# A change to a kernel

A Trainium2 kernel in Tile for eight cores. Each change is traced through the code before it is run; then its result is given, and at the end why.

## The reference

~~~python
import numpy as np
import jax
import jax.numpy as jnp
def _softmax(x, axis=-1):
    return jax.nn.softmax(x, axis=axis)
def _gelu(x):
    return jax.nn.gelu(x, approximate=True)
def _silu(x):
    return jax.nn.silu(x)
def _sigmoid(x):
    return jax.nn.sigmoid(x)
def _layernorm(x, axis=-1, eps=1e-05):
    m = jnp.mean(x, axis=axis, keepdims=True)
    v = jnp.var(x, axis=axis, keepdims=True)
    return (x - m) / jnp.sqrt(v + eps)
def _scatter_add(tgt, idx, src, axis=0):
    return tgt.at[idx].add(src)
def _segment_sum(src, seg, n):
    return jax.ops.segment_sum(src, seg, n)
kernel_name = 'mk_sandwich_d1_jaxref_r2_826f98'
def setup_float32(seed: int=0):
    np.random.seed(seed)
    _w = jnp.asarray
    def _L0_attn_setup():
        import math
        import jax, jax.numpy as jnp
        import numpy as np
        N_HEAD = 16
        STEP_DIM = 4
        def _make_mask(T):
            m = jnp.tril(jnp.ones((T, T), dtype=jnp.float32))
            cols = jnp.arange(T)
            keep_col = cols % STEP_DIM != STEP_DIM - 1
            return m * keep_col[None, :].astype(jnp.float32)
        key = jax.random.key(0)
        ks = jax.random.split(key, 9)
        B, T, C = (2, 1024, 512)
        s = 1.0 / math.sqrt(C)
        return {'x': jax.random.normal(ks[0], (B, T, C), dtype=jnp.float32), 'Wq': jax.random.normal(ks[1], (C, C), dtype=jnp.float32) * s, 'bq': jnp.zeros((C,), dtype=jnp.float32), 'Wk': jax.random.normal(ks[2], (C, C), dtype=jnp.float32) * s, 'bk': jnp.zeros((C,), dtype=jnp.float32), 'Wv': jax.random.normal(ks[3], (C, C), dtype=jnp.float32) * s, 'bv': jnp.zeros((C,), dtype=jnp.float32), 'Wp': jax.random.normal(ks[4], (C, C), dtype=jnp.float32) * s, 'bp': jnp.zeros((C,), dtype=jnp.float32)}
    _L0_attn_in = _L0_attn_setup()
    def _L0_ffn_setup():
        import jax, jax.numpy as jnp
        import numpy as np
        NUM_OPS, B, T, D = (8, 8, 256, 512)
        key = jax.random.key(0)
        k1, k2, k3, k4 = jax.random.split(key, 4)
        x = jax.random.normal(k1, (B, T, D), dtype=jnp.float32)
        W = jax.random.normal(k2, (NUM_OPS, D, D), dtype=jnp.float32) * 0.02
        b = jnp.zeros((NUM_OPS, D), dtype=jnp.float32)
        logits = 0.001 * jax.random.normal(k3, (NUM_OPS,), dtype=jnp.float32)
        u = jax.random.uniform(k4, (NUM_OPS,), dtype=jnp.float32, minval=1e-06, maxval=1.0 - 1e-06)
        return {'x': x, 'W': W, 'b': b, 'logits': logits, 'u': u}
    _L0_ffn_in = _L0_ffn_setup()
    _d = {'L0_attn_x': _L0_attn_in['x'], 'L0_attn_Wq': _L0_attn_in['Wq'], 'L0_attn_bq': _L0_attn_in['bq'], 'L0_attn_Wk': _L0_attn_in['Wk'], 'L0_attn_bk': _L0_attn_in['bk'], 'L0_attn_Wv': _L0_attn_in['Wv'], 'L0_attn_bv': _L0_attn_in['bv'], 'L0_attn_Wp': _L0_attn_in['Wp'], 'L0_attn_bp': _L0_attn_in['bp'], 'L0_ffn_W': _L0_ffn_in['W'], 'L0_ffn_b': _L0_ffn_in['b'], 'L0_ffn_logits': _L0_ffn_in['logits'], 'L0_ffn_u': _L0_ffn_in['u']}
    _x0 = _d['L0_attn_x']
    _d['L0_attn_x'] = jax.random.normal(jax.random.fold_in(jax.random.key(0), 1), (4, 2048, 512), dtype=_x0.dtype)
    del _x0
    return _d
def reference_float32(L0_attn_x, L0_attn_Wq, L0_attn_bq, L0_attn_Wk, L0_attn_bk, L0_attn_Wv, L0_attn_bv, L0_attn_Wp, L0_attn_bp, L0_ffn_W, L0_ffn_b, L0_ffn_logits, L0_ffn_u):
    def _L0_attn_ref(x, Wq, bq, Wk, bk, Wv, bv, Wp, bp):
        import math
        import jax, jax.numpy as jnp
        import numpy as np
        N_HEAD = 16
        STEP_DIM = 4
        def _make_mask(T):
            m = jnp.tril(jnp.ones((T, T), dtype=jnp.float32))
            cols = jnp.arange(T)
            keep_col = cols % STEP_DIM != STEP_DIM - 1
            return m * keep_col[None, :].astype(jnp.float32)
        B, T, C = x.shape
        H = N_HEAD
        D = C // H
        def heads(y):
            return y.reshape(B, T, H, D).transpose(0, 2, 1, 3)
        q = heads(x @ Wq + bq)
        k = heads(x @ Wk + bk)
        v = heads(x @ Wv + bv)
        att = jnp.einsum('bhtd,bhsd->bhts', q, k) * (1.0 / math.sqrt(D))
        mask = _make_mask(T)
        att = jnp.where(mask[None, None, :, :] == 0, -jnp.inf, att)
        att = jax.nn.softmax(att, axis=-1)
        y = jnp.einsum('bhts,bhsd->bhtd', att, v)
        y = y.transpose(0, 2, 1, 3).reshape(B, T, C)
        return y @ Wp + bp
    def _L0_ffn_ref(x, W, b, logits, u):
        import jax, jax.numpy as jnp
        import numpy as np
        NUM_OPS, B, T, D = (8, 8, 256, 512)
        gumbel = -jnp.log(-jnp.log(u))
        idx = jnp.argmax(jax.nn.log_softmax(logits) + gumbel)
        out = jnp.einsum('btd,de->bte', x, W[idx]) + b[idx]
        return out
    x = L0_attn_x
    x = x + _layernorm(_L0_attn_ref(_layernorm(x, axis=-1), L0_attn_Wq, L0_attn_bq, L0_attn_Wk, L0_attn_bk, L0_attn_Wv, L0_attn_bv, L0_attn_Wp, L0_attn_bp), axis=-1)
    x = x + _layernorm(_L0_ffn_ref(_layernorm(x, axis=-1), L0_ffn_W, L0_ffn_b, L0_ffn_logits, L0_ffn_u), axis=-1)
    return x
_drawn_inputs = setup_float32
def setup_float32(seed=0):
    import zlib
    import numpy as np
    out = dict(_drawn_inputs(seed))
    spreads = {'L0_attn_bq': (0.0, 0.1),
     'L0_attn_bk': (0.0, 0.1),
     'L0_attn_bv': (0.0, 0.1),
     'L0_attn_bp': (0.0, 0.1),
     'L0_ffn_b': (0.0, 0.1)}
    factors = {}
    for name, (base, spread) in spreads.items():
        noise = np.random.default_rng([zlib.crc32(name.encode()), seed]).standard_normal(out[name].shape)
        drawn = base * np.exp(spread * noise) if base else spread * noise
        out[name] = jnp.asarray(drawn.astype(out[name].dtype))
    for name, factor in factors.items():
        out[name] = (out[name] * factor).astype(out[name].dtype)
    return out
def setup_inputs():
    return {k: jnp.asarray(v).astype(jnp.bfloat16) for k, v in setup_float32(0).items()}
def reference(**inputs):
    out = reference_float32(**{k: v.astype(jnp.float32) for k, v in inputs.items()})
    return jax.tree.map(lambda v: v.astype(jnp.bfloat16), out)
~~~

## The kernel

This version passes the check below.

~~~python
import numpy as np
import concourse.bass as bass
import concourse.tile as tile
from concourse import mybir
from concourse.libnrt import PhysicalAddress, get_dma_mask_from_physical, logical_to_physical_core_id
BF = mybir.dt.bfloat16
F32 = mybir.dt.float32
ACT = mybir.ActivationFunctionType
OP = mybir.AluOpType
PSUM = bass.MemoryType.PSUM
NCORE = 8
D = 512
NH = 16
HD = 32
NCH = 4
CU = 64
QC = 256
KC = 384
EPS = 1e-5
SCALE = 1.0 / float(np.sqrt(HD))
DIAG = [(0, 256), (84, 172), (168, 88)]
BAND = 88
NP = 8
LAG = 2
def input_shard_spec():
    return {"L0_attn_x": (("core_a", "core_b"), None, None)}
def _key_time(p, i, key):
    j, w = divmod(key, 128)
    own = w // 64 == i
    u, r = divmod(64 * j + w % 64, 3)
    return 8 * u + 4 * (p if own else 1 - p) + r
def _mask_table():
    out = np.zeros((2, 128, 2, 3, BAND), np.float32)
    for p in range(2):
        for i in range(2):
            for j in range(3):
                for k in range(128):
                    t_key = _key_time(p, i, 128 * j + k)
                    for q in range(BAND):
                        uq, r = divmod(DIAG[j][0] + q, 4)
                        out[p, k, i, j, q] = float(t_key <= 8 * uq + 4 * p + r)
    return out
def _row_order():
    out = np.zeros((128, 128), np.float32)
    for u in range(32):
        for r in range(4):
            out[4 * u + r, 64 * (r % 2) + 32 * (r // 2) + u] = 1.0
    return out
def kernel(tc, ins, outs):
    nc = tc.nc
    x, out = ins["L0_attn_x"], outs[0]
    pid = nc.partition_id()
    par = pid % 2
    mask_dram = nc.inline_tensor(_mask_table().reshape(2, 128, 6 * BAND), name="causal_masks")
    perm_dram = nc.inline_tensor(_row_order(), name="row_order")
    ident_dram = nc.inline_tensor(np.eye(128, dtype=np.float32), name="ident128")
    ctx = []
    def pool(name, bufs=1, space=None):
        cm = tc.tile_pool(name=name, bufs=bufs, space=space) if space else tc.tile_pool(name=name, bufs=bufs)
        p = cm.__enter__()
        ctx.append(cm)
        return p
    const = pool("const")
    big = pool("big")
    work = pool("work", 2)
    xpool = pool("xpool", 5)
    xnpool = pool("xnpool", 8)
    small = pool("small", 6)
    ppool = pool("ppool", NP)
    ps_s = pool("ps_s", 3, PSUM)
    ps_pv = pool("ps_pv", 1, PSUM)
    ps_m = pool("ps_m", 1, PSUM)
    xo_d = x[0].rearrange("(c u h s k) d -> h c s u (k d)", c=NCH, u=CU, h=2, s=2, k=2)
    x_own = [big.tile([128, 2, D], BF, name=f"x_own{c}") for c in range(NCH)]
    def load_own(c, eng):
        for s in range(2):
            eng.dma_start(
                out=x_own[c][64 * s : 64 * s + 64].rearrange("p k d -> p (k d)"),
                in_=xo_d[bass.ds(par, 1), c, s].rearrange("o u e -> (o u) e"),
            )
    w_sb = {}
    def load_w(n, eng):
        w_sb[n] = const.tile([128, 4, D], BF, name=f"w_{n}")
        eng.dma_start(out=w_sb[n][:], in_=ins[f"L0_attn_W{n}"].rearrange("(a p) e -> p a e", p=128))
    ident_f = const.tile([128, 128], F32, name="ident_f")
    ident = const.tile([128, 128], BF, name="ident")
    perm = const.tile([128, 128], BF, name="perm")
    masks = const.tile([128, 2, 3, BAND], BF, name="masks")
    bq = const.tile([128, 4], BF, name="bq")
    bk = const.tile([128, 4], BF, name="bk")
    bvc = const.tile([128, 4], BF, name="bvc")
    bp = const.tile([128, D], BF, name="bp")
    bpr = const.tile([1, D], BF, name="bpr")
    nc.vector.memset(bp[:], 0.0)
    def load_half(c, s, eng):
        eng.dma_start(
            out=x_own[c][64 * s : 64 * s + 64].rearrange("p k d -> p (k d)"),
            in_=xo_d[bass.ds(par, 1), c, s].rearrange("o u e -> (o u) e"),
        )
    load_half(0, 0, nc.sync)
    load_half(0, 1, nc.scalar)
    nc.gpsimd.dma_start(out=ident[:], in_=ident_dram[:, :])
    load_half(1, 0, nc.scalar)
    load_w("k", nc.sync)
    nc.scalar.preload_act_table_set("natural_log_exp_and_others")
    load_half(1, 1, nc.sync)
    with nc.allow_non_contiguous_dma("bias columns"):
        nc.sync.dma_start(out=bk[:], in_=ins["L0_attn_bk"].rearrange("(a p) -> p a", p=128))
        load_w("v", nc.sync)
        load_w("q", nc.sync)
        nc.sync.dma_start(out=bq[:], in_=ins["L0_attn_bq"].rearrange("(a p) -> p a", p=128))
        for c in (2, 3):
            load_own(c, nc.sync)
        load_w("p", nc.sync)
        nc.sync.dma_start(out=bvc[:], in_=ins["L0_attn_bv"].rearrange("(a p) -> p a", p=128))
    nc.sync.dma_start(out=bpr[:], in_=ins["L0_attn_bp"][:].unsqueeze(0))
    lg = small.tile([1, 8], BF, name="lg")
    uu = small.tile([1, 8], BF, name="uu")
    nc.gpsimd.dma_start(out=masks[:].rearrange("p i j q -> p (i j q)"), in_=mask_dram[bass.ds(par, 1)].rearrange("o p e -> (o p) e"))
    nc.gpsimd.dma_start(out=lg[:], in_=ins["L0_ffn_logits"][:].unsqueeze(0))
    nc.gpsimd.dma_start(out=uu[:], in_=ins["L0_ffn_u"][:].unsqueeze(0))
    nc.gpsimd.dma_start(out=perm[:], in_=perm_dram[:, :])
    epst = const.tile([128, 1], F32, name="epst")
    nc.vector.memset(epst[:], EPS)
    w_f = const.tile([128, 4, D], BF, name="w_f")
    b_f = const.tile([128, D], BF, name="b_f")
    bfr = const.tile([1, D], BF, name="bfr")
    row0 = const.tile([128, 128], BF, name="row0")
    nc.vector.memset(row0[:], 0.0)
    nc.vector.memset(row0[0:1, :], 1.0)
    nc.vector.memset(b_f[:], 0.0)
    sel = {n: const.tile([1, 8], F32, name=f"sel_{n}") for n in ("l1", "l2", "sh", "ex", "sc0", "score", "m8")}
    sel1 = {n: const.tile([1, 1], F32, name=f"sel_{n}") for n in ("mx", "se", "lse")}
    i8 = const.tile([1, 8], mybir.dt.uint32, name="i8")
    i8i = const.tile([1, 8], mybir.dt.int32, name="i8i")
    def select_a():
        nc.scalar.activation(sel["l1"][:], uu[:], ACT.Ln)
        nc.scalar.activation(sel["l2"][:], sel["l1"][:], ACT.Ln, scale=-1.0)
        nc.vector.reduce_max(sel1["mx"][:], lg[:], axis=mybir.AxisListType.X)
        nc.vector.tensor_scalar(sel["sh"][:], lg[:], sel1["mx"][:], None, OP.subtract)
    def select_b():
        nc.scalar.activation(sel["ex"][:], sel["sh"][:], ACT.Exp, accum_out=sel1["se"][:])
        nc.scalar.activation(sel1["lse"][:], sel1["se"][:], ACT.Ln)
    def select_c():
        nc.vector.tensor_scalar(sel["sc0"][:], sel["sh"][:], sel1["lse"][:], None, OP.subtract)
        nc.vector.tensor_tensor(sel["score"][:], sel["sc0"][:], sel["l2"][:], OP.subtract)
        nc.vector.max_with_indices(sel["m8"][:], i8[:], sel["score"][:])
        nc.vector.tensor_copy(i8i[:], i8[:])
        _, vals = nc.values_load_multi_w_load_instructions(i8i[0:1, 0:1], engines=[mybir.EngineType.SP], min_val=0, max_val=7, skip_runtime_bounds_check_because="an index of the eight scores")
        idx = vals[0]
        nc.sync.dma_start(out=w_f[:], in_=ins["L0_ffn_W"][bass.ds(idx, 1)].rearrange("o (a p) e -> p (o a) e", p=128))
        nc.sync.dma_start(out=bfr[:], in_=ins["L0_ffn_b"][bass.ds(idx, 1)])
    def value_bias(ptile):
        for a in range(4):
            nc.tensor.matmul(ptile[0:1, :], bvc[:, a : a + 1], w_sb["p"][:, a], start=a == 0, stop=a == 3)
        nc.vector.tensor_tensor(bpr[:], ptile[0:1, :], bpr[:], OP.add)
    def center(w, row, brow, a):
        v = w[:, a] if a < 4 else brow[:]
        n = 128 if a < 4 else 1
        st = small.tile([128, 6], F32, name="st")
        mv = small.tile([128, 2], F32, name="mvc")
        nc.vector.bn_stats(st[0:n], v)
        nc.vector.bn_aggr(mv[0:n], st[0:n])
        nc.vector.tensor_scalar(v if a < 4 else row[0:1, :], v, mv[0:n, 0:1], None, OP.subtract)
    pow_c = const.tile([128, 4], F32, name="pow_c")
    nc.gpsimd.memset(pow_c[:], -0.5)
    def rstd_of(mv, n, on_act):
        r = small.tile([128, n], F32, name="rs%d" % n)
        if on_act:
            l = small.tile([128, n], F32, name="rl%d" % n)
            nc.scalar.activation(l[:], mv[:, :, 1], ACT.Ln, bias=epst[:])
            nc.scalar.activation(r[:], l[:], ACT.Exp, scale=-0.5)
        else:
            e = small.tile([128, n], F32, name="re%d" % n)
            nc.gpsimd.tensor_scalar(e[:], mv[:, :, 1], EPS, None, OP.add)
            nc.gpsimd.tensor_tensor(r[:], e[:], pow_c[:, 0:n], OP.pow)
        return r
    def stats(mv, i, v):
        st = small.tile([128, 6], F32, name="st")
        nc.vector.bn_stats(st[:], v)
        nc.vector.bn_aggr(mv[:, i], st[:])
    NB = NCH // 2
    xTo = [big.tile([128, 4, 3 * CU], BF, name=f"xTo{c}") for c in range(NCH)]
    xTd = [big.tile([128, 4, CU], BF, name=f"xTd{c}") for c in range(NCH)]
    QTC = [[big.tile([128, QC], BF, name=f"QT{c}_{g}") for g in range(4)] for c in range(NCH)]
    KTC = [big.tile([128, 12, 2, 64], BF, name=f"KT{c}") for c in range(NCH)]
    KS = [big.tile([128, 12 * 64], BF, name=f"KS{c}") for c in range(NCH)]
    KR = [big.tile([128, 12 * 64], BF, name=f"KR{c}") for c in range(NCH)]
    VB = [big.tile([128, 2, 3, NH, HD + 1], BF, name=f"V{b}") for b in range(NB)]
    yT = [big.tile([128, 4, QC], BF, name=f"yT{c}") for c in range(NCH)]
    def KT(c, g, j):
        return KTC[c][:, 3 * g + j].rearrange("p h w -> p (h w)")
    def place_keys(c, half, src):
        nc.vector.tensor_copy(KTC[c][:, :, half], src.rearrange("p (t w) -> p t w", w=64))
    def QT(c, g):
        return QTC[c][g][:]
    def V(c, j):
        return VB[c // 2][:, c % 2, j]
    Y = [big.tile([128, 2, 4, 4 * HD], BF, name=f"Y{c % 2}") for c in range(2)]
    pd = [[[big.tile([128, 2, 512], BF, name=f"pd{t}_{i}_{k}") for k in range(2)] for i in range(2)] for t in range(2)]
    recs = big.tile([128, 16, 8], F32, name="recs")
    for b in range(NB):
        nc.gpsimd.memset(VB[b][:, :, :, :, HD : HD + 1], 1.0)
    for i in range(2):
        for k in range(2):
            nc.gpsimd.memset(pd[0][i][k][:, :, 0 : DIAG[1][0]], 0.0)
            nc.gpsimd.memset(pd[1][i][k][:, :, 128 : DIAG[2][0]], 0.0)
    yT = [big.tile([128, 4, QC], BF, name=f"yT{c}") for c in range(NCH)]
    def copy_on(eng, dst, src):
        if eng == "act":
            nc.scalar.copy(dst, src)
        else:
            nc.vector.tensor_copy(dst, src)
    def transpose_to(xns, dests, ptile, engs):
        for i, xn in enumerate(xns):
            ptb = ptile[:].bitcast(BF)[:, D * i : D * i + D].rearrange("p (a r) -> p a r", a=4)
            for a in range(4):
                nc.tensor.transpose(ptb[:, a], xn[:, 128 * a : 128 * a + 128], ident[:])
        for i, ds in enumerate(dests):
            ptb = ptile[:].bitcast(BF)[:, D * i : D * i + D].rearrange("p (a r) -> p a r", a=4)
            for k, ((lo, n), dst) in enumerate(ds):
                src = ptb[:, :, lo : lo + n]
                if len(dst.shape) == 4:
                    src = src.rearrange("p a (s u) -> p a s u", s=dst.shape[2])
                copy_on(engs[(i + k) % len(engs)], dst, src)
    def mps_pro():
        t = ps_s.tile([128, 2, 512], F32, name="S")
        return t[:, 0]
    def mps_small():
        t = ps_m.tile([128, 512], F32, name="M")
        return t[:]
    def ln_dests(b):
        jobs = []
        for i in range(2):
            kv = xTo[2 * b + i][:].rearrange("p a (u r) -> p a r u", r=3)
            jobs.append((x_own[2 * b + i][:, 0], [((0, 128), kv[:, :, 0:3:2])]))
            jobs.append((x_own[2 * b + i][:, 1], [((0, 64), kv[:, :, 1]), ((64, 64), xTd[2 * b + i][:])]))
        return jobs
    class Rows:
        def __init__(self, b, lo, hi, on_act, mps, engs):
            self.part = ln_dests(b)[lo:hi]
            self.on_act, self.mps, self.engs = on_act, mps, engs
        def stats(self):
            n = len(self.part)
            self.mv = small.tile([128, n, 2], F32, name="mvx%d" % n)
            for i in range(n):
                stats(self.mv, i, self.part[i][0])
            self.rstd = rstd_of(self.mv, n, self.on_act)
        def norm(self):
            self.xns = []
            for i, (v, _) in enumerate(self.part):
                xn = xnpool.tile([128, D], BF, name="xn")
                nc.vector.tensor_scalar(xn[:], v, self.mv[:, i, 0:1], self.rstd[:, i : i + 1], OP.subtract, OP.mult)
                self.xns.append(xn)
        def turn(self):
            transpose_to(self.xns, [d for _, d in self.part], self.mps(), self.engs)
    def evict_bias(dst, src, bias, on_act):
        if on_act:
            nc.scalar.activation(dst, src, ACT.Identity, bias=bias)
        else:
            nc.vector.tensor_tensor(dst, src, bias.to_broadcast(dst.shape), OP.add)
    def keys_of(c, g, mps, on_act=False):
        cols = slice(128 * g, 128 * g + 128)
        pk = mps()
        for a in range(4):
            nc.tensor.matmul(pk[:, 0 : 3 * CU], w_sb["k"][:, a, cols], xTo[c][:, a], start=a == 0, stop=a == 3)
        evict_bias(KS[c][:, 192 * g : 192 * g + 192], pk[:, 0 : 3 * CU], bk[:, g : g + 1], on_act)
    def queries_of(c, g, mps, on_act=False):
        cols = slice(128 * g, 128 * g + 128)
        pq = mps()
        pq4 = pq[:, 0:QC].rearrange("p (u r) -> p u r", r=4)
        for a in range(4):
            nc.tensor.matmul(pq4[:, :, 0:3], w_sb["q"][:, a, cols], xTo[c][:, a].rearrange("p (u r) -> p u r", r=3), start=a == 0, stop=a == 3, skip_group_check=True)
            nc.tensor.matmul(pq4[:, :, 3], w_sb["q"][:, a, cols], xTd[c][:, a], start=False, stop=a == 3, skip_group_check=True)
        evict_bias(QTC[c][g][:], pq[:, 0:QC], bq[:, g : g + 1], on_act)
    def vals_of(b, j, mps, engs):
        pv = mps()
        for a in range(4):
            for i in range(2):
                nc.tensor.matmul(
                    pv[64 * i : 64 * i + 64, 0:D], xTo[2 * b + i][:, a, 64 * j : 64 * j + 64], w_sb["v"][:, a],
                    start=a == 0, stop=a == 3, skip_group_check=True)
        for i in range(2):
            rows = slice(64 * i, 64 * i + 64)
            copy_on(engs[i], VB[b][rows, i, j, :, 0:HD], pv[rows, 0:D].rearrange("p (h d) -> p h d", h=NH))
    def quad_steps(c):
        full = [(kc, j, 0) for kc in range(c) for j in range(3)]
        steps = [[(c, 1, DIAG[1][0]), (c, 0, 0)], [(c, 2, DIAG[2][0])] + full[:1]]
        full = full[1:]
        while full:
            steps.append(full[:2])
            full = full[2:]
        return steps
    turn = [0, 0]
    def scores(c, g, step):
        st = [ps_s.tile([128, 2, 512], F32, name="S") for _ in range(2)]
        for i, (kc, j, q0) in enumerate(step):
            for h in range(4):
                rows = slice(32 * h, 32 * h + 32)
                nc.tensor.matmul(
                    st[h // 2][:, h % 2, QC * i + q0 : QC * i + QC], KT(kc, g, j)[rows], QT(c, g)[rows, q0:QC],
                    start=True, stop=True, skip_group_check=True,
                )
        lo, hi = step[0][2], QC * len(step)
        if lo:
            t = 0 if step[0][1] == 1 else 1
            pts = pd[t][turn[t] % 2]
            turn[t] += 1
        else:
            pts = [ppool.tile([128, 2, 512], BF, name="P") for _ in range(2)]
        for k in range(2):
            nc.scalar.activation(pts[k][:, :, lo:hi], st[k][:, :, lo:hi], ACT.Exp, scale=SCALE)
        for k in range(2):
            for i, (kc, j, q0) in enumerate(step):
                if kc == c:
                    o = QC * i + q0
                    nc.gpsimd.tensor_tensor(
                        pts[k][:, :, o : o + BAND], pts[k][:, :, o : o + BAND],
                        masks[:, c % 2, j].unsqueeze(1).to_broadcast([128, 2, BAND]), OP.mult,
                    )
        return pts
    def values(g, step, pts, acc, first, last):
        for i, (kc, j, q0) in enumerate(step):
            for h in range(4):
                for b in range(q0 // 128, 2):
                    nc.tensor.matmul(
                        acc[:, b, h], pts[h // 2][:, h % 2, QC * i + 128 * b : QC * i + 128 * b + 128], V(kc, j)[:, 4 * g + h],
                        start=first and i == 0 and h == 0 and b == 0, stop=last and i == len(step) - 1, skip_group_check=True,
                    )
    def normalise(c, g, acc):
        rec = recs[:, 4 * c + g].rearrange("p (b h) -> p b h", b=2)
        nc.vector.reciprocal(rec, acc[:, :, :, HD])
        nc.vector.tensor_tensor(
            Y[c % 2][:, :, g].rearrange("p b (h d) -> p b h d", h=4), acc[:, :, :, 0:HD],
            rec.unsqueeze(3).to_broadcast([128, 2, 4, HD]), OP.mult)
    def turn_group(c, g, ptile):
        p2 = ptile[:, 0:QC].rearrange("p (b r) -> p b r", b=2)
        for b in range(2):
            nc.tensor.matmul(p2[:, b], Y[c % 2][:, b, g], perm[:], start=True, stop=True, skip_group_check=True)
        nc.vector.tensor_copy(
            yT[c][:, g].rearrange("p (z b u) -> p b z u", z=4, b=2), p2.rearrange("p b (z u) -> p b z u", z=4))
    def turn_y(c, b, ptile, eng="dve"):
        p4 = ptile.rearrange("p (g r) -> p g r", g=4)
        for g in range(4):
            nc.tensor.matmul(p4[:, g], Y[c % 2][:, b, g], perm[:], start=True, stop=True, skip_group_check=True)
        copy_on(
            eng, yT[c][:].rearrange("p g (z u) -> p g z u", z=4)[:, :, :, 32 * b : 32 * b + 32],
            p4.rearrange("p g (z u) -> p g z u", z=4))
    o_sb = x_own
    junk = work.tile([128, D], BF, name="junk")
    class Tail:
        def __init__(self, c, k, on_act):
            self.c, self.k, self.on_act = c, k, on_act
        def rest(self, v):
            mv = small.tile([128, 1, 2], F32, name="mvt")
            stats(mv, 0, v)
            return mv, rstd_of(mv, 1, self.on_act)
        def take(self, p):
            if not self.on_act:
                t = xpool.tile([128, D], F32, name="t")
                self.t = t[:]
                nc.vector.tensor_copy(self.t, p)
                _, self.rstd = self.rest(self.t)
                return
            self.t = p
            sq = small.tile([128, 1], F32, name="sq")
            r = small.tile([128, 1], F32, name="rl1")
            self.rstd = small.tile([128, 1], F32, name="rs1")
            nc.scalar.activation(junk[:], p, ACT.Square, accum_out=sq[:])
            nc.scalar.activation(r[:], sq[:], ACT.Ln, bias=epst[:], scale=1.0 / D)
            nc.scalar.activation(self.rstd[:], r[:], ACT.Exp, scale=-0.5)
        def proj(self):
            c, k = self.c, self.k
            y4 = yT[c][:].rearrange("p g (k e) -> p g k e", k=2)
            pp = mps_pro() if self.on_act else mps_small()
            nc.tensor.matmul(pp, row0[:], bp[:], start=True, stop=False)
            if self.on_act:
                self.pp = pp
                for g in range(3):
                    nc.tensor.matmul(pp, y4[:, g, k], w_sb["p"][:, g], start=False, stop=False)
                return
            for g in range(4):
                nc.tensor.matmul(pp, y4[:, g, k], w_sb["p"][:, g], start=False, stop=g == 3)
            self.take(pp)
        def proj_last(self):
            y4 = yT[self.c][:].rearrange("p g (k e) -> p g k e", k=2)
            nc.tensor.matmul(self.pp, y4[:, 3, self.k], w_sb["p"][:, 3], start=False, stop=True)
            self.take(self.pp)
        def add(self):
            self.x1 = x1 = xpool.tile([128, D], F32, name="x1")
            nc.vector.scalar_tensor_tensor(x1[:], self.t, self.rstd[:], x_own[self.c][:, self.k], OP.mult, OP.add)
            self.mv, self.rstd = self.rest(x1[:])
        def norm(self):
            self.xn = xn = xnpool.tile([128, D], BF, name="xn")
            nc.vector.tensor_scalar(xn[:], self.x1[:], self.mv[:, 0, 0:1], self.rstd[:], OP.subtract, OP.mult)
        def turn(self):
            self.xnT = work.tile([128, 4, 128], BF, name="xnT")
            transpose_to([self.xn], [[((0, 128), self.xnT[:])]], mps_pro() if self.on_act else mps_small(), ["act" if self.on_act else "dve"])
        def ffn(self):
            pf = mps_pro() if self.on_act else mps_small()
            nc.tensor.matmul(pf, row0[:], b_f[:], start=True, stop=False)
            for a in range(4):
                nc.tensor.matmul(pf, self.xnT[:, a], w_f[:, a], start=False, stop=a == 3)
            self.take(pf)
        def out(self):
            nc.vector.scalar_tensor_tensor(o_sb[self.c][:, self.k], self.t, self.rstd[:], self.x1[:], OP.mult, OP.add)
    recv = [nc.dram_tensor(f"recv{c}", [NCORE // 2, CU, 2, 2, 2 * D], BF) for c in range(NCH)]
    out_v = out.rearrange("b (c u h s k) d -> c b u h s (k d)", c=NCH, u=CU, h=2, s=2, k=2)
    with tc.collective(replica_groups=[list(range(8))], shared_outs=[r[:, :, :, :, :] for r in recv] + [t[:] for t in KR + VB], sems=NCH + 1 + NCH + NB) as cc:
        def partner(arm):
            rank = arm.logical % 8
            phys = logical_to_physical_core_id(arm.logical - rank + (rank ^ 1), arm.node_id_4, trn_type="TRN2")
            return PhysicalAddress.from_phys(phys), get_dma_mask_from_physical(arm.pa.phys, phys), get_dma_mask_from_physical(phys, arm.pa.phys)
        def k_sem(c):
            return cc.sems[NCH + 1 + c]
        def v_sem(b):
            return cc.sems[NCH + 1 + NCH + b]
        def send_keys(c):
            for arm in tc.SwitchCoreId([mybir.EngineType.Pool], n=512):
                pa, m, _ = partner(arm)
                cc.remote_dma(KR[c][:], KS[c][:], remote_sem=k_sem(c), pid=pa.pnc, routing_id=pa.rid, dma_engine_mask=m)
            place_keys(c, c % 2, KS[c][:])
        def send_values(b):
            for arm in tc.SwitchCoreId([mybir.EngineType.Pool], n=512):
                pa, m, _ = partner(arm)
                for i in range(2):
                    mine, there = slice(64 * i, 64 * i + 64), slice(64 - 64 * i, 128 - 64 * i)
                    cc.remote_dma(VB[b][there, i], VB[b][mine, i], remote_sem=v_sem(b), pid=pa.pnc, routing_id=pa.rid, dma_engine_mask=m)
        def wait_keys(c):
            for arm in tc.SwitchCoreId([mybir.EngineType.Pool], n=512):
                _, _, m = partner(arm)
                cc.wait_entry_barrier(synchronizes=[])
                cc.wait_inc(k_sem(c), m.bit_count(), acquire=[KR[c][:]])
            place_keys(c, 1 - c % 2, KR[c][:])
        def wait_values(b):
            for arm in tc.SwitchCoreId([mybir.EngineType.Pool], n=512):
                _, _, m = partner(arm)
                cc.wait_entry_barrier(synchronizes=[])
                cc.wait_inc(v_sem(b), 2 * m.bit_count(), acquire=[VB[b][:]])
        def send(c, ks=slice(0, 2), sem=None):
            sem = cc.sems[c if sem is None else sem]
            lo, hi = ks.start * D, ks.stop * D
            for arm in tc.SwitchCoreId([mybir.EngineType.Pool], n=512):
                rank = arm.logical % 8
                base = arm.logical - rank
                node = arm.node_id_4
                dst = logical_to_physical_core_id(base, node, trn_type="TRN2")
                pa = PhysicalAddress.from_phys(dst)
                if rank != 0:
                    m = get_dma_mask_from_physical(arm.pa.phys, dst)
                    for s in range(2):
                        cc.remote_dma(
                            recv[c][rank // 2, :, rank % 2, s, lo:hi],
                            o_sb[c][64 * s : 64 * s + 64, ks].rearrange("p k d -> p (k d)"),
                            remote_sem=sem, pid=pa.pnc, routing_id=pa.rid, dma_engine_mask=m,
                        )
        def receive(c, ks=slice(0, 2), sem=None):
            sem = cc.sems[c if sem is None else sem]
            lo, hi = ks.start * D, ks.stop * D
            for arm in tc.SwitchCoreId([mybir.EngineType.Pool], n=512):
                rank = arm.logical % 8
                base = arm.logical - rank
                node = arm.node_id_4
                dst = logical_to_physical_core_id(base, node, trn_type="TRN2")
                if rank == 0:
                    cc.wait_entry_barrier(synchronizes=[])
                    total = 0
                    for r in range(1, NCORE):
                        src = logical_to_physical_core_id(base + r, node, trn_type="TRN2")
                        total += 2 * get_dma_mask_from_physical(src, dst).bit_count()
                    cc.wait_inc(sem, total, acquire=[recv[c][:, :, :, :, lo:hi]])
        def store(c, ks=slice(0, 2), own=True):
            lo, hi = ks.start * D, ks.stop * D
            if own:
                for s in range(2):
                    nc.sync.dma_start(
                        out=recv[c][0, :, 0, s, lo:hi], in_=o_sb[c][64 * s : 64 * s + 64, ks].rearrange("p k d -> p (k d)"))
                return
            for arm in tc.SwitchCoreId([mybir.EngineType.SP], n=512):
                if arm.logical % 8:
                    continue
                if hi - lo == 2 * D:
                    nc.sync.dma_start(
                        out=out_v[c].rearrange("b u h s e -> b (u h s e)"),
                        in_=recv[c][:, :, :, :, :].rearrange("b u h s e -> b (u h s e)"))
                else:
                    for b in range(2):
                        nc.sync.dma_start(
                            out=out_v[c][2 * b : 2 * b + 2, :, :, :, lo:hi].rearrange("b u h s e -> b (u h s) e"),
                            in_=recv[c][2 * b : 2 * b + 2, :, :, :, lo:hi].rearrange("b u h s e -> b (u h s) e"))
        def mps_alt():
            alt[0] += 1
            return mps_small() if alt[0] % 2 else mps_pro()
        alt = [0]
        def K(c, g):
            return lambda: keys_of(c, g, [mps_pro, mps_alt, mps_small, mps_small][c], c == 0 and g % 2 == 0)
        def Q(c, g):
            early = c == 0 or (c == 1 and g == 0)
            return lambda: queries_of(c, g, mps_pro if c == 0 and g == 0 else mps_alt if c < 2 else mps_small, early)
        def VV(b, j):
            return lambda: vals_of(b, j, mps_small if b or j == 0 else mps_pro, ("dve", "dve") if b else ("dve", "act"))
        def YT(c, b):
            return lambda: turn_y(c, b, mps_small())
        def CW(a):
            return lambda: center(w_sb["p"], bp, bpr, a)
        def CF(a):
            return lambda: center(w_f, b_f, bfr, a)
        R0 = [Rows(0, i, i + 1, True, mps_pro, ["act"]) for i in range(4)]
        R1 = [Rows(1, lo, lo + 2, True, mps_small, ["dve"]) for lo in (0, 2)]
        T = [[Tail(c, k, c == 3) for k in range(2)] for c in range(NCH)]
        def SD(c):
            def f():
                send(c)
                store(c)
            return f
        def RV(c):
            def f():
                receive(c)
                store(c, own=False)
            return f
        def TG(g):
            return lambda: turn_group(3, g, mps_small())
        def SK(c):
            return lambda: send_keys(c)
        beside = {
            0: [
                [Q(0, 1), K(1, 0), select_a],
                [K(1, 1), lambda: wait_values(0)],
                [Q(0, 2), K(1, 2), select_b],
                [K(1, 3), SK(1)],
                [Q(0, 3), R1[0].stats, select_c],
                [Q(1, 0), R1[0].norm],
                [R1[0].turn],
                [Q(1, 1), lambda: wait_keys(1)],
            ],
            1: [
                [K(2, 0), R1[1].stats],
                [K(2, 1), R1[1].norm],
                [Q(1, 2), R1[1].turn],
                [K(2, 2), lambda: value_bias(mps_small())],
                [K(2, 3), CW(0)],
                [Q(1, 3), SK(2), CW(1)],
                [VV(1, 0), CW(2)],
                [VV(1, 1), CW(3)],
                [VV(1, 2), lambda: send_values(1), CW(4)],
                [Q(2, 0), CF(0)],
                [YT(0, 0), CF(1), lambda: wait_keys(2)],
                [YT(0, 1), CF(2), lambda: wait_values(1)],
            ],
            2: [
                [CF(3)],
                [T[0][0].proj],
                [Q(2, 1), T[0][0].add, CF(4)],
                [T[0][1].proj, T[0][0].norm],
                [T[0][1].add],
                [YT(1, 0), T[0][1].norm],
                [Q(2, 2)],
                [T[0][0].turn],
                [YT(1, 1)],
                [T[0][0].ffn],
                [Q(2, 3), T[0][0].out],
                [T[0][1].turn],
                [K(3, 0)],
                [T[0][1].ffn],
                [K(3, 1), T[0][1].out, SD(0)],
                [K(3, 2)],
                [K(3, 3), SK(3)],
                [T[1][0].proj],
                [Q(3, 0), T[1][0].add],
                [T[1][1].proj, T[1][0].norm, lambda: wait_keys(3)],
            ],
            3: [
                [T[1][1].add],
                [T[1][1].norm],
                [Q(3, 1)],
                [T[1][0].turn, RV(0)],
                [T[1][0].ffn],
                [T[1][1].turn, T[1][0].out],
                [YT(2, 0)],
                [YT(2, 1)],
                [Q(3, 2)],
                [T[1][1].ffn],
                [T[2][0].proj, T[1][1].out, SD(1)],
                [T[2][1].proj, T[2][0].add],
                [T[2][0].norm, T[2][1].add],
                [Q(3, 3), T[2][1].norm],
                [T[2][0].turn],
                [T[2][1].turn],
                [T[2][0].ffn],
                [T[2][1].ffn, T[2][0].out],
                [TG(0), T[2][1].out, SD(2)],
                [TG(1), RV(1)],
                [],
                [],
                [],
                [TG(2)],
            ],
        }
        E = mybir.EngineType
        with tc.manual_schedule(engines={E.PE, E.Activation, E.DVE, E.Pool}):
            warm_at = [mps_small()]
            def keep_warm(n):
                for _ in range(n):
                    nc.tensor.matmul(warm_at[0], row0[:], bp[:], start=True, stop=True, skip_group_check=True)
            keep_warm(11)
            R0[0].stats()
            R0[1].stats()
            R0[0].norm()
            R0[1].norm()
            R0[0].turn()
            keep_warm(2)
            R0[1].turn()
            keep_warm(4)
            R0[2].stats()
            R0[3].stats()
            for g in range(4):
                K(0, g)()
            R0[2].norm()
            R0[3].norm()
            R0[2].turn()
            send_keys(0)
            R0[3].turn()
            Q(0, 0)()
            VV(0, 0)()
            VV(0, 1)()
            wait_keys(0)
            VV(0, 2)()
            send_values(0)
            pending = []
            def flush(n):
                for _ in range(n):
                    if not pending:
                        return
                    c, g, step, pts, q, first, last = pending.pop(0)
                    if first:
                        q["acc"] = ps_pv.tile([128, 2, 4, HD + 1], F32, name="acc")
                    values(g, step, pts, q["acc"], first, last)
                    if last:
                        normalise(c, g, q["acc"])
            for c in range(NCH):
                rounds = []
                for g in range(4):
                    steps = quad_steps(c)
                    q = {}
                    for i, step in enumerate(steps):
                        rounds.append((c, g, step, q, i == 0, i == len(steps) - 1))
                for r, (c_, g, step, q, first, last) in enumerate(rounds):
                    pts = scores(c, g, step)
                    pending.append((c, g, step, pts, q, first, last))
                    n = len(pending) - LAG
                    if n > 0 and not (pending[0][5] and len(pending) < LAG + 2):
                        flush(min(n, 2))
                    for f in beside[c][r]:
                        f()
            flush(len(pending) - 1)
            for k in range(2):
                T[3][k].proj()
            flush(1)
            warm_at[0] = mps_pro()
            keep_warm(2)
            turn_group(3, 3, mps_small())
            for k in range(2):
                T[3][k].proj_last()
            RV(2)()
            keep_warm(8)
            for k in range(2):
                T[3][k].add()
            for k in range(2):
                T[3][k].norm()
                T[3][k].turn()
                keep_warm(3)
            for k in range(2):
                T[3][k].ffn()
            for k in range(2):
                T[3][k].out()
                send(3, slice(k, k + 1), 3 + k)
                store(3, slice(k, k + 1))
            for k in range(2):
                receive(3, slice(k, k + 1), 3 + k)
                store(3, slice(k, k + 1), own=False)
    for cm in reversed(ctx):
        cm.__exit__(None, None, None)
~~~

## The check

Each version is built for the chip and then run in the instruction-level simulator with its race detector on. The run must end, and the outputs must be finite and agree with the reference within bounds. A version can fail by a data race, a semaphore race, a deadlock, NaN or inf, wrong values, a read of memory that it has not written, or a refusal by the build. The simulator fills memory that was never written with NaN and refuses most reads of bytes that still belong to an earlier tile. Tile gives a tile its slot at its first write; tiles of one tag take their slots in the order in which the code first writes them, while other ready work may be reordered; a deadlock over slots is found when the kernel is built.

## Change 1, to the kernel above

~~~diff
--- before.py
+++ after.py
@@ -20,6 +20,8 @@
 SCALE = 1.0 / float(np.sqrt(HD))
 DIAG = [(0, 256), (84, 172), (168, 88)]
 BAND = 88
+TILES = (1, 0, 2)
+NEVER = -1e30
 NP = 8
 LAG = 2
 def input_shard_spec():
@@ -33,12 +35,12 @@
     out = np.zeros((2, 128, 2, 3, BAND), np.float32)
     for p in range(2):
         for i in range(2):
-            for j in range(3):
+            for n, j in enumerate(TILES):
                 for k in range(128):
                     t_key = _key_time(p, i, 128 * j + k)
                     for q in range(BAND):
                         uq, r = divmod(DIAG[j][0] + q, 4)
-                        out[p, k, i, j, q] = float(t_key <= 8 * uq + 4 * p + r)
+                        out[p, k, i, n, q] = 0.0 if t_key <= 8 * uq + 4 * p + r else NEVER
     return out
 def _row_order():
     out = np.zeros((128, 128), np.float32)
@@ -213,11 +215,11 @@
             nc.vector.tensor_copy(dst, src)
     def transpose_to(xns, dests, ptile, engs):
         for i, xn in enumerate(xns):
-            ptb = ptile[:].bitcast(BF)[:, D * i : D * i + D].rearrange("p (a r) -> p a r", a=4)
+            ptb = ptile.bitcast(BF)[:, D * i : D * i + D].rearrange("p (a r) -> p a r", a=4)
             for a in range(4):
                 nc.tensor.transpose(ptb[:, a], xn[:, 128 * a : 128 * a + 128], ident[:])
         for i, ds in enumerate(dests):
-            ptb = ptile[:].bitcast(BF)[:, D * i : D * i + D].rearrange("p (a r) -> p a r", a=4)
+            ptb = ptile.bitcast(BF)[:, D * i : D * i + D].rearrange("p (a r) -> p a r", a=4)
             for k, ((lo, n), dst) in enumerate(ds):
                 src = ptb[:, :, lo : lo + n]
                 if len(dst.shape) == 4:
@@ -226,9 +228,14 @@
     def mps_pro():
         t = ps_s.tile([128, 2, 512], F32, name="S")
         return t[:, 0]
+    bank = ps_m.tile([128, 512], F32, name="M")
+    halves = [0]
     def mps_small():
-        t = ps_m.tile([128, 512], F32, name="M")
-        return t[:]
+        return bank[:]
+    def mps_half():
+        halves[0] += 1
+        i = halves[0] % 2
+        return bank[:, 256 * i : 256 * i + 256]
     def ln_dests(b):
         jobs = []
         for i in range(2):
@@ -302,6 +309,12 @@
                     start=True, stop=True, skip_group_check=True,
                 )
         lo, hi = step[0][2], QC * len(step)
+        late = [n for n, (kc, j, _) in enumerate(step) if kc == c]
+        for h in range(4 if late else 0):
+            gap = QC * (len(step) - 1) + step[-1][2] - lo if len(late) == 2 else BAND
+            band = st[h // 2][:, h % 2, lo : lo + gap * len(late)].rearrange("p (n w) -> p n w", n=len(late))[:, :, 0:BAND]
+            n0 = TILES.index(step[0][1])
+            nc.tensor.matmul(band, ident[:], masks[:, c % 2, n0 : n0 + len(late)], start=False, stop=True, skip_group_check=True)
         if lo:
             t = 0 if step[0][1] == 1 else 1
             pts = pd[t][turn[t] % 2]
@@ -310,14 +323,6 @@
             pts = [ppool.tile([128, 2, 512], BF, name="P") for _ in range(2)]
         for k in range(2):
             nc.scalar.activation(pts[k][:, :, lo:hi], st[k][:, :, lo:hi], ACT.Exp, scale=SCALE)
-        for k in range(2):
-            for i, (kc, j, q0) in enumerate(step):
-                if kc == c:
-                    o = QC * i + q0
-                    nc.gpsimd.tensor_tensor(
-                        pts[k][:, :, o : o + BAND], pts[k][:, :, o : o + BAND],
-                        masks[:, c % 2, j].unsqueeze(1).to_broadcast([128, 2, BAND]), OP.mult,
-                    )
         return pts
     def values(g, step, pts, acc, first, last):
         for i, (kc, j, q0) in enumerate(step):
@@ -488,17 +493,13 @@
                         nc.sync.dma_start(
                             out=out_v[c][2 * b : 2 * b + 2, :, :, :, lo:hi].rearrange("b u h s e -> b (u h s) e"),
                             in_=recv[c][2 * b : 2 * b + 2, :, :, :, lo:hi].rearrange("b u h s e -> b (u h s) e"))
-        def mps_alt():
-            alt[0] += 1
-            return mps_small() if alt[0] % 2 else mps_pro()
-        alt = [0]
         def K(c, g):
-            return lambda: keys_of(c, g, [mps_pro, mps_alt, mps_small, mps_small][c], c == 0 and g % 2 == 0)
+            return lambda: keys_of(c, g, mps_half if c else mps_pro, c == 0 and g % 2 == 0)
         def Q(c, g):
             early = c == 0 or (c == 1 and g == 0)
-            return lambda: queries_of(c, g, mps_pro if c == 0 and g == 0 else mps_alt if c < 2 else mps_small, early)
+            return lambda: queries_of(c, g, mps_half if c or g else mps_pro, early)
         def VV(b, j):
-            return lambda: vals_of(b, j, mps_small if b or j == 0 else mps_pro, ("dve", "dve") if b else ("dve", "act"))
+            return lambda: vals_of(b, j, mps_small if b or j == 0 else mps_pro, ("dve", "act"))
         def YT(c, b):
             return lambda: turn_y(c, b, mps_small())
         def CW(a):
@@ -506,7 +507,7 @@
         def CF(a):
             return lambda: center(w_f, b_f, bfr, a)
         R0 = [Rows(0, i, i + 1, True, mps_pro, ["act"]) for i in range(4)]
-        R1 = [Rows(1, lo, lo + 2, True, mps_small, ["dve"]) for lo in (0, 2)]
+        R1 = [Rows(1, i, i + 1, True, mps_half, ["dve"]) for i in range(4)]
         T = [[Tail(c, k, c == 3) for k in range(2)] for c in range(NCH)]
         def SD(c):
             def f():
@@ -519,7 +520,7 @@
                 store(c, own=False)
             return f
         def TG(g):
-            return lambda: turn_group(3, g, mps_small())
+            return lambda: turn_group(3, g, mps_half())
         def SK(c):
             return lambda: send_keys(c)
         beside = {
@@ -527,28 +528,28 @@
                 [Q(0, 1), K(1, 0), select_a],
                 [K(1, 1), lambda: wait_values(0)],
                 [Q(0, 2), K(1, 2), select_b],
-                [K(1, 3), SK(1)],
-                [Q(0, 3), R1[0].stats, select_c],
-                [Q(1, 0), R1[0].norm],
-                [R1[0].turn],
-                [Q(1, 1), lambda: wait_keys(1)],
+                [K(1, 3), SK(1), R1[0].stats],
+                [Q(0, 3), R1[0].norm, select_c],
+                [Q(1, 0), R1[1].stats],
+                [R1[0].turn, R1[1].norm],
+                [R1[1].turn, lambda: wait_keys(1), R1[2].stats],
             ],
             1: [
-                [K(2, 0), R1[1].stats],
-                [K(2, 1), R1[1].norm],
-                [Q(1, 2), R1[1].turn],
+                [Q(1, 1), R1[2].norm],
+                [K(2, 0), R1[3].stats],
+                [K(2, 1), R1[2].turn, R1[3].norm],
+                [Q(1, 2), R1[3].turn],
                 [K(2, 2), lambda: value_bias(mps_small())],
-                [K(2, 3), CW(0)],
-                [Q(1, 3), SK(2), CW(1)],
+                [K(2, 3), SK(2), CW(0)],
+                [Q(1, 3), CW(1)],
                 [VV(1, 0), CW(2)],
                 [VV(1, 1), CW(3)],
                 [VV(1, 2), lambda: send_values(1), CW(4)],
-                [Q(2, 0), CF(0)],
-                [YT(0, 0), CF(1), lambda: wait_keys(2)],
-                [YT(0, 1), CF(2), lambda: wait_values(1)],
+                [Q(2, 0), YT(0, 0), CF(0), lambda: wait_keys(2)],
+                [YT(0, 1), CF(1), lambda: wait_values(1)],
             ],
             2: [
-                [CF(3)],
+                [CF(2), CF(3)],
                 [T[0][0].proj],
                 [Q(2, 1), T[0][0].add, CF(4)],
                 [T[0][1].proj, T[0][0].norm],
~~~

### Trace

1. The hunks, in order.
 - Constants: `TILES = (1, 0, 2)` and `NEVER = -1e30`.
 - `_mask_table`: slot n holds tile `TILES[n]`, and the values become 0 or -1e30.
 - `transpose_to`: `ptile[:].bitcast` becomes `ptile.bitcast`.
 - `ps_m`: one tile `bank` (2 KiB, one PSUM bank). `mps_small` returns all of it; `mps_half` returns 256-column halves in turn.
 - `scores`: per head, an added matmul of `ident` with `masks` into the score bank, `start=False`. The GpSimd multiplies after Exp go.
 - `mps_alt` is removed. K, Q, R1 and TG use `mps_half`. The second half of every VV is copied on ACT.
 - `R1` becomes four one-part Rows. The `beside` lists for c = 0, 1 and 2 are reordered.

2. Mask table. For n=0, j=1, the band starts at `DIAG[1][0]` = 84; for n=1, j=0, at 0; for n=2, j=2, at 168. The shape stays [2,128,2,3,88], so the DMA reshape still fits. The load remains a cast on the GpSimd queue, which the Trainium skill assigns to that path. -1e30 fits bf16's exponent range. In the identity product, 0 × -1e30 is zero with a sign, so no NaN arises. Exp of about -1.8e29 should be 0.

3. Are the band's addresses right?
 - First step of any c: `[(c,1,84),(c,0,0)]`, `lo`=84, `late`=[0,1], `gap` = 256·1 + 0 − 84 = 172. The slice is 84:428, viewed as (2,172) and cut to 88: columns 84..171 and 256..343. These are q0=84 in part 0 and q0=0 in part 1. `n0`=`TILES.index(1)`=0, so slots 0 and 1 hold tiles 1 and 0.
 - Second step: `(c,2,168)`, `lo`=168, `gap`=88, columns 168..255, `n0`=2, one slot.
 - Later steps: `late` is empty and no matmul is issued.
 - `ident` is [128,128] and `masks[...]` is [128,n,88], both bf16 in SBUF; the output is fp32 PSUM within one bank, at most 176 columns. The operands are legal, and the addresses match.

4. Does the added matmul really add? The scores are written by `st[h // 2][:, h % 2, QC * i + q0 : QC * i + QC]` with `start=True`, the i loop outside and the h loop inside. `st[k]` is [128,2,512] fp32, so each (h//2, h%2) is one whole 2 KiB bank, and both parts i=0 and i=1 of head h go into that bank. The Trainium skill's PSUM page says a `first_mm` matmul clears the written bits of the whole bank on the quadrants it writes, not only of its own columns; data stays, and the next matmul without the flag overwrites wherever the bit is clear.

5. Run for c=0, g=0, first step, head 0.
 - i=0: writes columns 84..255, bits set there.
 - i=1: `start=True` clears all 512 bits on all four quadrants, then writes 256..511 and sets only those bits.
 - Mask matmul, `start=False`: at 256..343 the bits are set, so the result is score + mask. At 84..171 the bits are clear, so the score is overwritten with 0 or -1e30.

 Exp therefore gives exactly 1 or 0 in the whole band of tile j=1. The score is lost there. No instruction between sets those bits again: heads 1 to 3 use other banks, and `skip_group_check=True` only drops the group check.

6. Same question for the second step. For c=0, `full` is empty, so the only part is `(0,2,168)`: its bits are set when the mask comes and it adds correctly. For c=1..3 the step is `[(c,2,168), (0,0,0)]`; the second part's `start=True` clears 168..255, and the mask overwrites that band too. A middle round of c=2, such as two full tiles, carries no mask and is unaffected, since the two starts there never accumulate.

7. Was this harmless before? The old code masked after Exp on SBUF, so two starts in one bank cost nothing: nothing accumulated. The clear only matters now. Elsewhere the code uses one start per bank and quadrant where accumulation interleaves (`values`: `start=first and i == 0 and h == 0 and b == 0`; `queries_of`: the `xTd` matmul has `start=False`), which agrees with whole-bank clearing.

8. How large is the error? Queries and keys come from layer-normed rows times weights scaled 1/sqrt(512), so scaled scores have spread near 1, and exp of them ranges over several times. Replacing them by weight 1 in 88 query columns of the j=1 tile, on all heads and chunks, changes early softmax rows grossly. The projection is then layer-normed, which rescales a small average to unit size, so later rows shift visibly too. All values stay finite, since the other keys keep positive weight.

9. The shared `bank`. Could a start in one half break a group in the other? Each group's matmuls are issued together on PE under `manual_schedule` (`keys_of`: a=0..3 in a row; `queries_of`: pairs), and a completed half is only read. Data survives a bit clear. Reader against PE writer in one bank and one tensor is serialised by the dependency tracking; nothing here is unordered. `vals_of` starts at partitions 64·i, separate quadrants, so one start does not clear the other's bits.

10. Shapes of halves: the K region is 192 columns, Q and TG 256, and one R1 transpose is 512 bf16 = 1024 B = 256 fp32 columns. `ptile` is now an AP in each caller, so `bitcast` applies. These fit.

11. Order in `beside`. Round counts: c=0 has 8 lists for 8 rounds; c=1 has 12 for 4×3. Q(1,1) at round 0 precedes its scores at round 3; Q(1,2) at round 3 precedes round 6; Q(1,3) at round 6 precedes round 9. R1[0] and R1[1] turn before K(2,0); R1[3] turns at round 3, before VV(1,0) at round 7. Each R1 part takes one `mvx1`, `rl1` and `rs1` slot of six, within the window. No cycle over slots shows.

12. Removing the Pool multiply leaves `pts` written by ACT and read by PE, a dependency tracked through the tile. Exp reads lo:hi, every column of which was written. The zero-filled prefixes of `pd` (84 columns, and 128..167) stay untouched. The mask matmul spans all row groups after a 32-row one in the same bank; the skill's collision statement is about different row tiles of one tiling mode, so it does not settle this pair.

13. Weighing: the overwritten score bands of steps 5 and 6 occur on every schedule, with finite results. A row-tile collision is only a possibility. The forecast is finite but wrong outputs.

Verdict before the run: it gives wrong values (chance of passing: 5 in 100).

### Result

The version gave wrong values.

~~~text
AssertionError: relative error 7.559441e-02 > 2e-2
assert 0.07559440734460106 < 0.02
~~~

## Trying a fix

Steps 4 to 6 already found the fault behind the relative error 7.559441e-02 against the bound 2e-2: the second part's `start=True` in `scores` clears the first band's bits, so the mask replaces scores. A repair must start each bank once, on part 0.

~~~diff
--- before.py
+++ after.py
@@ -307,5 +307,5 @@
                 nc.tensor.matmul(
                     st[h // 2][:, h % 2, QC * i + q0 : QC * i + QC], KT(kc, g, j)[rows], QT(c, g)[rows, q0:QC],
-                    start=True, stop=True, skip_group_check=True,
+                    start=i == 0, stop=True, skip_group_check=True,
                 )
         lo, hi = step[0][2], QC * len(step)
~~~

Part 0 clears all four quadrants of the bank and part 1 writes disjoint columns whose bits are clear, so it overwrites stale data and keeps part 0's bits. The mask then adds in both bands. No tile, slot or instruction is added. What remains is a second value error in the reordered lists or the shared bank that the first one hid; the counts and orders recounted there hold, so a pass is likely. Chance of passing: 90 in 100.

The patched version passed the check.

The passing run confirms that one start per bank, on part 0, lets the mask add to both bands; the patched version was not run on a chip. One start per bank is not the only repair, as the try's "must" would have it: a mask matmul for part 0 issued before part 1's `start=True` would also add, since a start clears bits and leaves the data. The patch cures the fault and gives up nothing: the mask matmul, the halves of `bank` and the reordered lists all stay. `scores` is the only place where the change accumulates onto a bank with two starts, so no other place needs mending.

## Why change 1 failed

The deciding rule is from the Trainium skill's PSUM page, measured on trn2: a start clears the written bits of the whole bank on the quadrants it writes, and a later matmul without one overwrites where the bit is clear. A chip would therefore give wrong sums too, without an error. In the first kernel the two starts were harmless, because the mask was multiplied in after Exp and nothing accumulated.

The trace in hindsight. Steps 4 and 5 decided it, and step 6 extended it to the second step for c = 1 to 3; all three hold.

Step 8's size was an estimate, and the result confirms a visible but finite error.

The patched version keeps the shared `bank`, the reordered lists and the mask matmul spanning all row groups, so the doubts of steps 9, 11 and 12 raised no complaint in the simulator. Tile gives the row-group pair of step 12 queue order only, and whether it collides on a chip was not run. The trace named it as a possibility only, and the patched version has it too.

To carry over. When a change makes a matmul accumulate with `start=False` onto columns written earlier, list every `start=True` issued in that bank and quadrant between the write and the add; one to other columns of the bank clears the bits, and the add becomes an overwrite.
